# Two expert-choice MoE layers around a phase-scan attention layer

A Trainium2 kernel in raw Bass, and a series of changes to it. Each change is traced through the code, then its result is given.

The kernel runs an expert-choice feed-forward layer, an attention layer built on a phase scan, and a second feed-forward layer over 2048 tokens. In `ffn_dve` the router probabilities are formed, a digit-by-digit search finds each expert's threshold for 256 tokens, and ranks turn the picks into token indices. GpSimd gathers token rows from DRAM and scatters gated outputs back with an accumulating DMA, while Tensor, Scalar and Vector carry eight experts through `take`, `evacuate`, `fc1`, `fc2` and `output`. PSUM is split into `quad`, four banks in one tensor, and four single banks `bank[0]` to `bank[3]`. Each engine runs its own queue, and named semaphores, one set per feed-forward layer, order the queues; `Chain.link` makes an engine wait for its own last result.

## The inputs

The reference program's inputs, by name, type and shape:

~~~text
L0_attn_x: float32 [4, 512, 128]
L0_attn_attn_W: float32 [128, 256]
L0_attn_attn_b: float32 [256]
L0_attn_freq_W: float32 [256, 64]
L0_attn_freq_b: float32 [64]
L0_attn_out_W: float32 [128, 128]
L0_attn_out_b: float32 [128]
L0_attn_proj_W: float32 [128, 128]
L0_attn_proj_b: float32 [128]
L0_attn_identity: float32 [128]
L0_ffn_norm_weight: float32 [128]
L0_ffn_router_w: float32 [8, 128]
L0_ffn_router_b: float32 [8]
L0_ffn_fc1_w: float32 [8, 512, 128]
L0_ffn_fc1_b: float32 [8, 512]
L0_ffn_fc2_w: float32 [8, 128, 512]
L0_ffn_fc2_b: float32 [8, 128]
~~~

## The kernel

This version passes the check below. Parts that the changes do not touch are left out, as marked.

~~~python
from contextlib import ExitStack
import numpy as np
import concourse.bass as bass
from concourse import mybir
BATCHES, SEQ, C = 4, 512, 128
P = 128
TOKENS = BATCHES * SEQ
TILES = TOKENS // P
TPB = SEQ // P
EXPERTS, FF = 8, 512
CAP = TOKENS // EXPERTS
FT = FF // P
CT = CAP // P
NF = 64
STEPS = (SEQ - 1).bit_length()
PAD = SEQ // 2
ROW = C + EXPERTS
BLOB = FF + FT * C + FT
LN_EPS, RMS_EPS, MM_EPS, GATE_EPS = 1e-5, 1e-5, 1e-6, 1e-9
PER_TURN = float(1.0 / (2.0 * np.pi))
ROUND = 1.5 * 2.0**23
TWO_PI = 6.283185
DIGITS = 8
SHIFTS = [26, 22, 18, 14, 10, 6, 2, 0]
SEGS = P // EXPERTS
ALU = mybir.AluOpType
ACT = mybir.ActivationFunctionType
# ... lines 28 to 31 left out
X = mybir.AxisListType.X
CF = {}
# ... lines 34 to 36 left out
CF_WIDTH = sum(w for _, w in CF.values())
# ... lines 38 to 60 left out
    def __init__(self, eng, sem):
        self.eng, self.sem, self.n, self.base = eng, sem, 0, 0
    def mark(self, ins):
        ins.then_inc(self.sem, 1)
        self.n += 1
    def wait(self):
        self.eng.wait_ge(self.sem, self.base + self.n)
    def link(self, ins):
        self.mark(ins)
        self.wait()
def build(nc, x, attn_w, attn_b, freq_w, freq_b, out_w, out_b, proj_w, proj_b, identity,
          norm_w, router_wt, router_b, blob, fc2_b, const_f, const_i, out):
    ctx = ExitStack()
    with ctx:
        def sb(name, shape, dt=F32):
            return ctx.enter_context(nc.sbuf_tensor(name, shape, dt))
        def sem(name):
            return ctx.enter_context(nc.semaphore(name))
        rows_dram = [nc.dram_tensor(f"rows{k}", [TOKENS, ROW], F32, kind="Internal").ap() for k in range(2)]
        acc_dram = [nc.dram_tensor(f"acc{k}", [TOKENS, C], F32, kind="Internal").ap() for k in range(2)]
        cf = sb("cf", [P, CF_WIDTH])
        ci = sb("ci", [P, 2 * DIGITS], I32)
        def at_const(name):
            return CF[name][0], CF[name][0] + CF[name][1]
        def const(name):
            return cf[:, slice(*at_const(name))]
        ident = const("ident")
# ... lines 88 to 96 left out
        router_bias = sb("router_bias", [P, EXPERTS])
        normed_t = sb("normed_t", [P, 2, SEQ])
        logits = sb("logits", [P, TILES, EXPERTS])
        expd = sb("expd", [P, TILES, EXPERTS])
        tok_max = sb("tok_max", [P, TILES])
        tok_sum = sb("tok_sum", [P, TILES])
        tok_rec = sb("tok_rec", [P, TILES])
        prob_et = sb("prob_et", [P, EXPERTS, TILES])
        prob_wide = sb("prob_wide", [P, TILES, EXPERTS, SEGS])
        prefix = sb("prefix", [P, 1], I32)
        cand = sb("cand", [P, 1], I32)
        digit = sb("digit", [P, 1], I32)
        passing = sb("passing", [P, 1])
        enough = sb("enough", [P, 1], BF16)
        prob_all = sb("prob_all", [P, BATCHES, SEQ])
        compared = sb("compared", [P, TOKENS], BF16)
        prob_t = sb("prob_t", [P, P])
        above = sb("above", [P, P])
        equal = sb("equal", [P, P])
        equal_rank = sb("equal_rank", [P, P])
        picked_eq = sb("picked_eq", [P, P])
        picked = sb("picked", [P, P])
        rank = sb("rank", [P, P])
        ranks_bf = sb("ranks_bf", [P, 2, P], BF16)
        tile_cnt = sb("tile_cnt", [P, 3])
        allowed = sb("allowed", [P, 1])
        picked_end = sb("picked_end", [P, 1])
# ... lines 124 to 165 left out
        quad = ctx.enter_context(nc.psum_tensor("quad", [P, 4, SEQ], F32))
        bank = [ctx.enter_context(nc.psum_tensor(f"bank{i}", [P, SEQ], F32)) for i in range(4)]
        s_const = sem("s_const")
        s_x = [sem(f"s_x{b}") for b in range(BATCHES)]
        s_wts = sem("s_wts")
        s_zeros = sem("s_zeros")
        s_fc2_bias = sem("s_fc2_bias")
        s_expert = [sem(f"s_expert{e}") for e in range(EXPERTS)]
        s_pool = sem("s_pool")
        s_setup = sem("s_setup")
        s_attn_setup = sem("s_attn_setup")
        s_out = sem("s_out")
        s_dve = sem("s_dve")
        ffn = []
        for k in range(2):
            f = {}
            for n in ("normed", "normed_act", "shift", "norm_ps", "norm_t", "logit", "centred", "exp", "prob",
                      "prob_et", "prob_ps", "prob_t", "wide", "cand_ps", "prob_all", "enough", "digit_ps", "cnt", "cnt_ps",
                      "pcnt", "pcnt_ps", "owner", "rank_ps", "token_act", "token", "gates", "gsum_ps", "rows",
                      "take_ps", "take_t", "hid_ps", "hid", "y_ps", "y", "acc", "res",
                      *(f"taken{e}" for e in range(EXPERTS)),
                      *(f"back{b}" for b in range(BATCHES))):
                f[n] = sem(f"s{k}_{n}")
            ffn.append(f)
        a_shift = sem("a_shift")
        a_normed = sem("a_normed")
        a_normed_act = sem("a_normed_act")
        a_norm_ps = sem("a_norm_ps")
        a_norm_t = sem("a_norm_t")
        a_qv_ps = sem("a_qv_ps")
# ... lines 196 to 212 left out
        def _(sp):
# ... lines 214 to 220 left out
            sp.dma_start(router_bias[:, :], router_b.rearrange("(a e) -> a e", a=1).to_broadcast([P, EXPERTS]))\
              .then_inc(s_const, 16)
            sp.dma_start(attn_w_sb[:, :], attn_w).then_inc(s_wts, 16)
            sp.dma_start(attn_b_sb[:, :], attn_b).then_inc(s_wts, 16)
            sp.dma_start(freq_in[:, :, :], freq_w.rearrange("(h p) n -> p h n", p=P)).then_inc(s_wts, 16)
            sp.dma_start(out_w_sb[:, :], out_w).then_inc(s_wts, 16)
            sp.dma_start(proj_w_sb[:, :], proj_w).then_inc(s_wts, 16)
            sp.dma_start(ident_col[:, :], identity.rearrange("(p a) -> p a", a=1)).then_inc(s_wts, 16)
            for half in range(2):
                sp.dma_start(rows3[:, 0, half * NF:(half + 1) * NF],
                             freq_b.rearrange("(a n) -> a n", a=1).to_broadcast([3, NF])).then_inc(s_wts, 16)
            for n, b in enumerate((out_b, proj_b)):
                sp.dma_start(rows3[:, 1 + n, :], b.rearrange("(a n) -> a n", a=1).to_broadcast([3, C]))\
                  .then_inc(s_wts, 16)
            for k in range(2):
                f = ffn[k]
                sp.wait_ge(f["prob"], 1)
                sp.dma_start(rows_dram[k].rearrange("(t p) n -> p t n", p=P), normed[:, :, :]).then_inc(f["rows"], 16)
                if k == 0:
                    sp.dma_start(fc2_bias[:, :, :].rearrange("p e c -> p (e c)"),
                                 fc2_b.rearrange("(a e) c -> a (e c)", a=1).to_broadcast([P, EXPERTS * C]))\
                      .then_inc(s_fc2_bias, 16)
                    for e in range(EXPERTS):
                        sp.dma_start(weights[:, e, :], blob_e[e, :, :]).then_inc(s_expert[e], 16)
# ... lines 245 to 253 left out
            sp.wait_ge(s_out, 16 * BATCHES)
        def attention_setup(chain):
            g = nc.gpsimd
            chain.eng.wait_ge(s_const, 16 * 5)
            chain.eng.wait_ge(s_wts, 16 * 10)
            g.tensor_copy(q[:, :, 0:PAD], ident_col[:, :].rearrange("p (a b) -> p a b", a=1)
                          .to_broadcast([P, BATCHES, PAD])).then_inc(s_attn_setup, 1)
            for d in range(2):
                g.tensor_scalar(freq_sb[:, :, d, :], freq_in[:, :, :], PER_TURN, None, ALU.mult)\
                    .then_inc(s_attn_setup, 1)
            chain.link(g.tensor_scalar(rows3[:, 0, :], rows3[:, 0, :], PER_TURN, None, ALU.mult))
            chain.link(g.tensor_tensor(rows3[:, 0, :], rows3[:, 0, :], cf[0:3, slice(*at_const("quarter"))], ALU.add))
            rest = rows3[:, :, :].rearrange("p a c -> p (a c)")
            for n in range(3):
                chain.link(g.tensor_copy(parts3[:, n, :], rest))
                if n < 2:
                    chain.link(g.tensor_tensor(rest3[:, n, :], rest, parts3[:, n, :], ALU.subtract))
                    rest = rest3[:, n, :]
            third = cf[0:3, slice(*at_const("third"))]
            for n in range(3):
                chain.link(g.tensor_scalar(pick3[:, n, :], parts3[:, n, :], third[:, n:n + 1], None, ALU.mult))
            chain.link(g.tensor_tensor(pick3[:, 0, :], pick3[:, 0, :], pick3[:, 1, :], ALU.add))
            g.tensor_tensor(bias3[:, :, :].rearrange("p a c -> p (a c)"), pick3[:, 0, :], pick3[:, 2, :], ALU.add)\
                .then_inc(s_attn_setup, 1)
        @block.gpsimd
        def _(pool):
# ... lines 280 to 288 left out
            def gather(f, k, e):
                pool.wait_ge(f["token"], e // 2 + 1)
                for c in range(CT):
                    n = e * CT + c
                    nc.gpsimd.indirect_dma_start(
                        out=taken[:, e, c, :], out_offset=None, in_=rows_dram[k],
                        in_offset=bass.IndirectOffsetOnAxis(ap=token_i[:, n:n + 1], axis=0))\
                      .then_inc(f[f"taken{e}"], 16)
            def scatter(f, k, e):
                pool.wait_ge(f["acc"], 16 * BATCHES + 32 * e)
                pool.wait_ge(f["y"], e + 1)
                for c in range(CT):
                    n = e * CT + c
                    nc.gpsimd.indirect_dma_start(
                        out=acc_dram[k], out_offset=bass.IndirectOffsetOnAxis(ap=token_i[:, n:n + 1], axis=0),
                        in_=y_gated[:, e % 4, c, :], in_offset=None, compute_op=ALU.add).then_inc(f["acc"], 16)
            for k in range(2):
                f = ffn[k]
                pool.wait_ge(f["rows"], 16)
                ahead = EXPERTS
                for e in range(ahead):
                    gather(f, k, e)
                for e in range(EXPERTS):
                    scatter(f, k, e)
                    if e + ahead < EXPERTS:
                        gather(f, k, e + ahead)
        @block.scalar
        def _(act):
            def normalise_odd(b, ready):
                for g in range(b * TPB + 1, (b + 1) * TPB, 2):
                    ins = nc.scalar.activation(normed[:, g, 0:C], xres[:, g, :], ACT.Identity,
                                               bias=shift_by[:, g:g + 1], scale=newton[:, 1, g:g + 1])
                ins.then_inc(ready, 1)
            def ffn_act(k):
                f = ffn[k]
                nc.scalar.preload_act_table(ACT.Exp)
                act.wait_ge(f["shift"], 1)
                normalise_odd(0, f["normed_act"])
                normalise_odd(1, f["normed_act"])
                if k == 0:
                    act.wait_ge(s_const, 16 * 5)
                for b in range(BATCHES):
                    act.wait_ge(f["norm_ps"], b + 1)
                    if b >= 2:
                        act.wait_ge(f["logit"], b - 1)
                    nc.scalar.activation(normed_t[:, b % 2, :], bank[b % 2][:, :], ACT.Copy, scale=norm_col[:, 0:1])\
                      .then_inc(f["norm_t"], 1)
                    if b < 2:
                        normalise_odd(b + 2, f["normed_act"])
                act.wait_ge(f["centred"], 1)
                nc.scalar.activation(expd[:, :, :], logits[:, :, :], ACT.Exp).then_inc(f["exp"], 1)
                act.wait_ge(f["prob"], 1)
                for b in range(BATCHES):
                    tiles = slice(b * TPB, (b + 1) * TPB)
                    nc.scalar.activation(
                        prob_wide[:, tiles, :, :],
                        normed[:, tiles, C:ROW].rearrange("p t (e a) -> p t e a", a=1)
                        .to_broadcast([P, TPB, EXPERTS, SEGS]), ACT.Copy).then_inc(f["wide"], 1)
                for b in range(BATCHES):
                    act.wait_ge(f["cand_ps"], b + 1)
                    nc.scalar.activation(prob_all[:, b, :], quad[:, b, :], ACT.Copy).then_inc(f["prob_all"], 1)
                act.wait_ge(f["prob_ps"], 1)
                nc.scalar.activation(prob_t[:, :], bank[0][:, 0:P], ACT.Copy).then_inc(f["prob_t"], 1)
                act.wait_ge(f["rank_ps"], 4)
                for m in range(2 * CT):
                    n = TILES - 2 * CT + m
                    nc.scalar.activation(before[:, n, 0:P - 1], quad[:, 3, m * P:(m + 1) * P - 1], ACT.Sign,
                                         bias=const("half")[:, m % CT:m % CT + 1], scale=-1.0,
                                         accum_out=token_in[:, n:n + 1])
                nc.scalar.activation(token_f[:, TILES - 2 * CT:TILES],
                                     quad[:, 3, :].rearrange("p (m t) -> p m t", t=P)[:, :, P - 1], ACT.Copy)\
                    .then_inc(f["token_act"], 1)
                for e in range(EXPERTS):
                    for half in range(2):
                        act.wait_ge(f["hid_ps"], 2 * e + half + 1)
                        for t in range(2):
                            ft = 2 * half + t
# ... lines 366 to 370 left out
            nc.scalar.preload_act_table(ACT.Sin)
            act.wait_ge(a_shift, 1)
            normalise_odd(0, a_normed_act)
            normalise_odd(1, a_normed_act)
            for b in range(BATCHES):
                act.wait_ge(a_norm_ps, b + 1)
                if b >= 2:
                    act.wait_ge(a_qv_ps, b - 1)
                nc.scalar.activation(normed_t[:, b % 2, :], bank[b % 2][:, :], ACT.Copy).then_inc(a_norm_t, 1)
                if b < 2:
                    normalise_odd(b + 2, a_normed_act)
                act.wait_ge(a_qv_ps, b + 1)
                nc.scalar.activation(q[:, b, PAD:PAD + SEQ], bank[2][:, :], ACT.Identity,
                                     bias=attn_b_sb[:, 0:1])
                nc.scalar.activation(v[:, b, :], bank[3][:, :], ACT.Identity,
                                     bias=attn_b_sb[:, 1:2]).then_inc(a_qv, 1)
            def copy_q(b, u):
                act.wait_ge(a_qt, u + 1)
                nc.scalar.activation(q[:, b, PAD:PAD + SEQ], bank[b % 2][:, :], ACT.Copy).then_inc(a_q, 1)
            def sines(b, u):
                act.wait_ge(a_frac, u + 1)
                nc.scalar.activation(waves[:, b % 2, :], frac[:, b % 2, :], ACT.Sin, scale=-TWO_PI)\
                  .then_inc(a_waves, 1)
            def whole_turns(b, u):
                act.wait_ge(a_f, u + 1)
                nc.scalar.activation(turns[:, b % 2, :], quad[:, b % 2, :], ACT.Copy, bias=ROUND).then_inc(a_turns, 1)
            for u in range(BATCHES):
                if u >= 3:
# ... lines 399 to 415 left out
        def _(dve):
            chain = Chain(dve, s_dve)
            link = chain.link
            def token_stats(b):
                for g in range(b * TPB, (b + 1) * TPB):
                    chain.mark(nc.vector.bn_stats(stats[:, g, :], xres[:, g, :]))
                chain.wait()
                for g in range(b * TPB, (b + 1) * TPB):
                    chain.mark(nc.vector.bn_aggr(mv[:, g, :], stats[:, g, :]))
            def inverse_root(mul, add, ready):
                val, y, y2 = newton[:, 0, :], newton[:, 1, :], newton[:, 2, :]
                link(nc.vector.tensor_scalar(val, mv[:, :, 1], mul, add, ALU.mult, ALU.add))
                link(nc.vector.tensor_scalar(y.bitcast(I32), val.bitcast(I32), -0.5, 1597463007.0,
                                             ALU.mult, ALU.add))
                for _ in range(3):
                    link(nc.vector.tensor_tensor(y2, y, y, ALU.mult))
                    link(nc.vector.scalar_tensor_tensor(newton_b[:, :], y2, -0.5, val, ALU.mult, ALU.mult))
                    link(nc.vector.scalar_tensor_tensor(y, newton_b[:, :], 1.5, y, ALU.add, ALU.mult))
                nc.vector.scalar_tensor_tensor(shift_by[:, :], mv[:, :, 0], -1.0, y, ALU.mult, ALU.mult)\
                    .then_inc(ready, 1)
            def normalise_even(ready):
                for b in range(BATCHES):
                    for g in range(b * TPB, (b + 1) * TPB, 2):
                        ins = nc.vector.tensor_scalar(normed[:, g, 0:C], xres[:, g, :], mv[:, g, 0:1],
                                                      newton[:, 1, g:g + 1], ALU.subtract, ALU.mult)
                    ins.then_inc(ready, 1)
            def over_tiles(a):
                return a.rearrange("p (t a) -> p t a", a=1).to_broadcast([P, TILES, EXPERTS])
            def ffn_dve(k):
# ... lines 445 to 447 left out
                normalise_even(f["normed"])
                dve.wait_ge(f["logit"], BATCHES)
                link(nc.vector.tensor_tensor(
                    logits[:, :, :], bank[2][:, 0:P].rearrange("p (t e) -> p t e", e=EXPERTS),
                    router_bias[:, :].rearrange("p (a e) -> p a e", a=1).to_broadcast([P, TILES, EXPERTS]), ALU.add))
                link(nc.vector.tensor_reduce(tok_max[:, :], logits[:, :, :], X, ALU.max))
                nc.vector.tensor_tensor(logits[:, :, :], logits[:, :, :], over_tiles(tok_max[:, :]),
                                        ALU.subtract).then_inc(f["centred"], 1)
                dve.wait_ge(f["exp"], 1)
                link(nc.vector.tensor_reduce(tok_sum[:, :], expd[:, :, :], X, ALU.add))
                link(nc.vector.reciprocal(tok_rec[:, :], tok_sum[:, :]))
                nc.vector.tensor_tensor(normed[:, :, C:ROW], expd[:, :, :], over_tiles(tok_rec[:, :]),
                                        ALU.mult).then_inc(f["prob"], 1)
                nc.vector.tensor_tensor(
                    prob_et[:, :, :], expd[:, :, :].rearrange("p t e -> p e t"),
                    tok_rec[:, :].rearrange("p (a t) -> p a t", a=1).to_broadcast([P, EXPERTS, TILES]),
                    ALU.mult).then_inc(f["prob_et"], 1)
                link(nc.vector.memset(prefix[:, :], 0))
                dve.wait_ge(f["prob_all"], BATCHES)
                link(nc.vector.tensor_tensor(cand[:, :], prefix[:, :], ci[:, 0:1], ALU.bitwise_or))
                for d in range(DIGITS):
                    link(nc.vector.tensor_scalar(compared[:, :], prob_all[:, :, :].rearrange("p a b -> p (a b)"),
                                                 cand[:, :].bitcast(F32), None, ALU.is_ge, ALU.add,
                                                 accum_out=passing[:, :]))
                    nc.vector.tensor_scalar(enough[:, :], passing[:, :], float(CAP), None, ALU.is_ge)\
                        .then_inc(f["enough"], 1)
                    last = d == DIGITS - 1
                    if not last:
                        link(nc.vector.tensor_tensor(cand[:, :], prefix[:, :], ci[:, d + 1:d + 2], ALU.bitwise_or))
                    dve.wait_ge(f["digit_ps"], d + 1)
                    link(nc.vector.tensor_scalar(digit[:, :], bank[1][:, 0:1], -1.0, None, ALU.add))
                    shift = ci[:, DIGITS + d:DIGITS + d + 1]
                    if not last:
                        chain.mark(nc.vector.scalar_tensor_tensor(cand[:, :], digit[:, :], shift, cand[:, :],
                                                                  ALU.logical_shift_left, ALU.bitwise_or))
                    link(nc.vector.scalar_tensor_tensor(prefix[:, :], digit[:, :], shift, prefix[:, :],
                                                        ALU.logical_shift_left, ALU.bitwise_or))
                thr = prefix[:, :].bitcast(F32)
                dve.wait_ge(f["prob_t"], 1)
                chain.mark(nc.vector.tensor_scalar(above[:, :], prob_t[:, :], thr, None, ALU.is_gt, ALU.add,
                                                   accum_out=tile_cnt[:, 0:1]))
                nc.vector.tensor_scalar(equal[:, :], prob_t[:, :], thr, None, ALU.is_equal, ALU.add,
                                        accum_out=tile_cnt[:, 1:2]).then_inc(f["cnt"], 1)
                dve.wait_ge(f["cnt"], 1)
                link(nc.vector.tensor_tensor_scan(equal_rank[:, :], equal[:, :], equal[:, :], 0.0,
                                                  ALU.add, ALU.bypass))
                dve.wait_ge(f["cnt_ps"], 1)
                link(nc.vector.tensor_scalar(allowed[:, :], bank[1][:, 8:9], -1.0, float(CAP), ALU.mult, ALU.add))
                link(nc.vector.tensor_tensor(allowed[:, :], allowed[:, :], bank[1][:, 9:10], ALU.subtract))
                link(nc.vector.scalar_tensor_tensor(picked_eq[:, :], equal_rank[:, :], allowed[:, :], equal[:, :],
                                                    ALU.is_le, ALU.mult))
                nc.vector.scalar_tensor_tensor(picked[:, :], picked_eq[:, :], 1.0, above[:, :], ALU.mult, ALU.add,
                                               accum_out=tile_cnt[:, 2:3]).then_inc(f["pcnt"], 1)
                dve.wait_ge(f["pcnt"], 1)
                nc.vector.tensor_tensor(gates_t[:, :], prob_t[:, :], picked[:, :], ALU.mult).then_inc(f["gates"], 1)
                link(nc.vector.tensor_tensor_scan(rank[:, :], picked[:, :], picked[:, :], 0.0, ALU.add, ALU.bypass))
                dve.wait_ge(f["pcnt_ps"], 1)
                first_slot = bank[1][:, 16:17]
                for par in range(2):
# ... lines 507 to 510 left out
                nc.vector.scalar_tensor_tensor(owner[:, :], const("slot"), first_slot, own[:, :],
                                               ALU.is_ge, ALU.mult).then_inc(f["owner"], 1)
                for n in range(4):
                    cols = slice(4 * n, 4 * n + 4)
                    if n < 3:
                        dve.wait_ge(f["rank_ps"], n + 1)
                        ranks = quad[:, n, :].rearrange("p (m t) -> p m t", t=P)
                        chain.mark(nc.vector.tensor_copy(token_f[:, cols], ranks[:, :, P - 1]))
# ... lines 519 to 524 left out
                    else:
                        dve.wait_ge(f["token_act"], 1)
                        link(nc.vector.tensor_scalar(token_in[:, cols], token_in[:, cols], 0.5, (P - 1) / 2,
                                                     ALU.mult, ALU.add))
                    nc.vector.tensor_tensor(token_i[:, cols], token_f[:, cols], token_in[:, cols],
                                            ALU.add).then_inc(f["token"], 1)
                dve.wait_ge(f["gsum_ps"], 1)
                link(nc.vector.tensor_scalar(gate_cap[:, :], bank[3][:, 0:TILES], GATE_EPS, None, ALU.max))
                link(nc.vector.reciprocal(gate_rec[:, :], gate_cap[:, :]))
                link(nc.vector.tensor_scalar(gate_sum[:, :], gate_rec[:, :], 0.5, None, ALU.mult))
                def evacuate(e):
                    dve.wait_ge(f["take_ps"], e + 1)
                    nc.vector.tensor_scalar(taken_t[:, e % 2, :], bank[e % 2][:, 0:CAP], norm_col[:, 0:1], None,
                                            ALU.mult).then_inc(f["take_t"], 1)
                def output(e):
                    dve.wait_ge(f["y_ps"], e + 1)
                    if e >= 4:
                        dve.wait_ge(f["acc"], 16 * BATCHES + 32 * (e - 3))
                    link(nc.vector.tensor_tensor(
                        y_sum[:, e % 2, :, :], bank[2 + e % 2][:, 0:CAP].rearrange("p (a c) -> p a c", a=CT),
                        fc2_bias[:, e, :].rearrange("p (a c) -> p a c", a=1).to_broadcast([P, CT, C]), ALU.add))
                    for c in range(CT):
                        ins = nc.vector.tensor_scalar(y_gated[:, e % 4, c, :], y_sum[:, e % 2, c, :],
                                                      taken[:, e, c, C + e:C + e + 1], None, ALU.mult)
                    ins.then_inc(f["y"], 1)
                if k == 0:
                    dve.wait_ge(s_fc2_bias, 16)
                evacuate(0)
                for e in range(1, EXPERTS):
                    evacuate(e)
                    if e >= 2:
                        output(e - 2)
                output(EXPERTS - 2)
                output(EXPERTS - 1)
            def residual(k, b):
                f = ffn[k]
                dve.wait_ge(f[f"back{b}"], 16)
                for g in range(b * TPB, (b + 1) * TPB):
                    ins = nc.vector.scalar_tensor_tensor(xres[:, g, :], acc_sb[:, g, :], gate_sum[:, g:g + 1],
                                                         xres[:, g, :], ALU.mult, ALU.add)
                    if g < (b + 1) * TPB - 1:
                        chain.mark(ins)
                ins.then_inc(f["res"], 1)
                dve.wait_ge(f["res"], b + 1)
            for b in range(BATCHES):
                dve.wait_ge(s_x[b], 16)
                token_stats(b)
            dve.wait_ge(s_const, 16 * 5)
            nc.vector.tensor_copy(ranks_bf[:, :, P - 1], const("base"))
            nc.vector.tensor_copy(same_bf[:, :], const("same")).then_inc(s_setup, 1)
            ffn_dve(0)
            for b in range(BATCHES):
                residual(0, b)
                token_stats(b)
            chain.wait()
            inverse_root(1.0, LN_EPS, a_shift)
            normalise_even(a_normed)
            def fractions(b, u, first=False):
                dve.wait_ge(a_turns, u + 1)
                if not first:
                    dve.wait_ge(a_waves, u - 1)
                nc.vector.scalar_tensor_tensor(frac[:, b % 2, :], turns[:, b % 2, :], -ROUND, quad[:, b % 2, :],
                                               ALU.add, ALU.subtract).then_inc(a_frac, 1)
            def unit_norm(b, u, first=False):
                z = quad[:, 2 + b % 2, :].rearrange("p (t c) -> p t c", c=C)
                dve.wait_ge(a_z, u + 1)
                link(nc.vector.tensor_reduce(z_max[:, b % 2, :], z, X, ALU.max, apply_absolute_value=True))
                link(nc.vector.tensor_scalar(z_max[:, b % 2, :], z_max[:, b % 2, :], MM_EPS, None, ALU.add))
                link(nc.vector.reciprocal(z_rec[:, b % 2, :], z_max[:, b % 2, :]))
                if not first:
                    dve.wait_ge(a_qt, u - 1)
                nc.vector.tensor_tensor(
                    q_tok[:, b % 2, :, :], z,
                    z_rec[:, b % 2, :].rearrange("p (t a) -> p t a", a=1).to_broadcast([P, TPB, C]),
                    ALU.mult).then_inc(a_qtok, 1)
            for u in range(BATCHES):
                fractions(u, u, first=u < 2)
# ... lines 602 to 614 left out
            def add_projected(b):
                dve.wait_ge(a_proj, b + 1)
                link(nc.vector.tensor_tensor(
                    xres[:, b * TPB:(b + 1) * TPB, :], bank[2 + b % 2][:, :].rearrange("p (t c) -> p t c", c=C),
                    xres[:, b * TPB:(b + 1) * TPB, :], ALU.add))
                token_stats(b)
            for b in range(BATCHES):
                dve.wait_ge(a_q, units - BATCHES + b + 1)
                if b >= 2:
                    dve.wait_ge(a_proj, b - 1)
                nc.vector.tensor_tensor(gated[:, b % 2, :], q[:, b, PAD:PAD + SEQ], v[:, b, :],
                                        ALU.mult).then_inc(a_gated, 1)
                if b >= 1:
                    add_projected(b - 1)
# ... lines 629 to 633 left out
        def _(pe):
            def transposes(b, ready, ps_free=None):
                for t in range(TPB):
                    ins = nc.tensor.transpose(bank[b % 2][:, t * P:(t + 1) * P], normed[:, b * TPB + t, 0:C], ident)
                ins.then_inc(ready, 1)
            def ffn_pe(k):
                f = ffn[k]
                def logit_tiles(b):
                    pe.wait_ge(f["norm_t"], b + 1)
                    for t in range(TPB):
                        g = b * TPB + t
                        ins = nc.tensor.matmul(bank[2][:, g * EXPERTS:(g + 1) * EXPERTS],
                                               normed_t[:, b % 2, t * P:(t + 1) * P], router_sb[:, :],
                                               start=True, stop=True)
                    ins.then_inc(f["logit"], 1)
# ... lines 649 to 651 left out
                    transposes(b, f["norm_ps"])
                    if b >= 1:
                        logit_tiles(b - 1)
                logit_tiles(BATCHES - 1)
                pe.wait_ge(f["prob_et"], 1)
                nc.tensor.transpose(bank[0][:, 0:P], prob_et[:, :, :].rearrange("p e t -> p (e t)"), ident)\
                    .then_inc(f["prob_ps"], 1)
                for b in range(BATCHES):
                    pe.wait_ge(f["wide"], b + 1)
                    for t in range(TPB):
                        ins = nc.tensor.transpose(quad[:, b, t * P:(t + 1) * P],
                                                  prob_wide[:, b * TPB + t, :, :].rearrange("p e j -> p (e j)"), ident)
                    ins.then_inc(f["cand_ps"], 1)
                for d in range(DIGITS):
                    pe.wait_ge(f["enough"], d + 1)
                    nc.tensor.matmul(bank[1][:, 0:1], same_bf[:, :], enough[:, :], start=True, stop=True)\
                        .then_inc(f["digit_ps"], 1)
                pe.wait_ge(f["cnt"], 1)
                nc.tensor.matmul(bank[1][:, 8:9], const("same"), tile_cnt[:, 0:1], start=True, stop=True)
                nc.tensor.matmul(bank[1][:, 9:10], const("below"), tile_cnt[:, 1:2], start=True, stop=True)\
                    .then_inc(f["cnt_ps"], 1)
                pe.wait_ge(f["pcnt"], 1)
                nc.tensor.matmul(bank[1][:, 16:17], const("below"), tile_cnt[:, 2:3], start=True, stop=True)\
                    .then_inc(f["pcnt_ps"], 1)
                pe.wait_ge(f["gates"], 1)
                nc.tensor.matmul(bank[3][:, 0:TILES], gates_t[:, :], const("tile_of"), start=True, stop=True)\
                    .then_inc(f["gsum_ps"], 1)
                pe.wait_ge(f["owner"], 1)
# ... lines 680 to 688 left out
                def take(e):
                    pe.wait_ge(f[f"taken{e}"], 32)
                    for c in range(CT):
                        ins = nc.tensor.transpose(bank[e % 2][:, c * P:(c + 1) * P], taken[:, e, c, 0:C], ident)
                    ins.then_inc(f["take_ps"], 1)
                def fc1(e):
                    pe.wait_ge(f["take_t"], e + 1)
                    if k == 0:
                        pe.wait_ge(s_expert[e], 16)
                    for ft in range(FT):
                        ins = nc.tensor.matmul(quad[:, 2 * (e % 2) + ft // 2, (ft % 2) * CAP:(ft % 2 + 1) * CAP],
                                               weights[:, e, ft * P:(ft + 1) * P], taken_t[:, e % 2, :],
                                               start=True, stop=True)
                        if ft % 2:
                            ins.then_inc(f["hid_ps"], 1)
                def fc2(e):
                    if e >= 2:
                        pe.wait_ge(f["y"], e - 1)
                    for c in range(CT):
                        for ft in range(FT):
                            if c == 0 and ft % 2 == 0:
                                pe.wait_ge(f["hid"], 2 * e + ft // 2 + 1)
                            ins = nc.tensor.matmul(bank[2 + e % 2][:, c * P:(c + 1) * P],
                                                   hidden[:, e % 2, ft, c * P:(c + 1) * P],
                                                   weights[:, e, FF + ft * C:FF + (ft + 1) * C],
                                                   start=ft == 0, stop=ft == FT - 1)
                    ins.then_inc(f["y_ps"], 1)
                pe.wait_ge(f["token"], 4)
                take(0)
                for e in range(EXPERTS):
# ... lines 719 to 738 left out
            def phases(b, u, shift, first=False):
# ... lines 740 to 749 left out
                nc.tensor.matmul(f_ps, freq_sb[:, 0, :, :].rearrange("p d n -> p (d n)"),
                                 q[:, b, bass.ds(PAD - shift, SEQ)], start=False, stop=False)
                nc.tensor.matmul(f_ps, bias3[:, 0, :], ones3[:, :], start=False, stop=True).then_inc(a_f, 1)
            def row_bias(dst, which):
                nc.tensor.matmul(dst, ones3[:, 0:P], bias3[:, which:which + 1, :].to_broadcast([3, TPB, C]),
                                 start=True, stop=False)
            def scanned(b, u, first=False):
                pe.wait_ge(a_waves, u + 1)
                if not first:
                    pe.wait_ge(a_qtok, u - 1)
                z_ps = quad[:, 2 + b % 2, :]
                for t in range(TPB):
                    nc.tensor.matmul(z_ps[:, t * P:(t + 1) * P], waves[:, b % 2, t * P:(t + 1) * P], out_w_sb[:, :],
                                     start=t == 0, stop=False, skip_group_check=True)
                nc.tensor.matmul(z_ps, ones3[:, 0:P], bias3[:, 1:2, :].to_broadcast([3, TPB, C]),
                                 start=False, stop=True, skip_group_check=True).then_inc(a_z, 1)
            def back(b, u, first=False):
                pe.wait_ge(a_qtok, u + 1)
                if not first:
                    pe.wait_ge(a_q, u - 1)
                for t in range(TPB):
                    ins = nc.tensor.transpose(bank[b % 2][:, t * P:(t + 1) * P], q_tok[:, b % 2, t, :], ident)
                ins.then_inc(a_qt, 1)
            pe.wait_ge(s_attn_setup, 4)
            for u in range(BATCHES):
                phases(u, u, 1, first=True)
# ... lines 776 to 799 left out
_INS = ["x", "attn_w", "attn_b", "freq_w", "freq_b", "out_w", "out_b", "proj_w", "proj_b", "identity",
        "norm_w", "router_wt", "router_b", "blob", "fc2_b", "const_f", "const_i"]
def kernel(L0_attn_x, L0_attn_attn_W, L0_attn_attn_b, L0_attn_freq_W, L0_attn_freq_b, L0_attn_out_W, L0_attn_out_b,
# ... lines 803 to 817 left out
    for name, a in zip(_INS, data):
        a = np.ascontiguousarray(a)
        arrays[f"in_{name}"] = a
        args.append(nc.dram_tensor(f"in_{name}", a.shape, mybir.dt.from_np(a.dtype), kind="ExternalInput").ap())
    out = nc.dram_tensor("out", (BATCHES, SEQ, C), F32, kind="ExternalOutput").ap()
# ... lines 823 to 826 left out
~~~

## The check

Each version is built for the chip and then run in the instruction-level simulator with its race detector on. The run must end, and the outputs must be finite and agree with the reference within bounds. A version can fail by a data race (a PSUM bank conflict among them), a semaphore race, a deadlock, NaN or inf, wrong values, a read of memory that it has not written, or a refusal by the build. The simulator fills memory that was never written with NaN and refuses most reads of bytes that still belong to an earlier tile.

## Change 1, to the kernel above

~~~diff
--- before.py
+++ after.py
@@ -463,10 +463,10 @@
                     tok_rec[:, :].rearrange("p (a t) -> p a t", a=1).to_broadcast([P, EXPERTS, TILES]),
                     ALU.mult).then_inc(f["prob_et"], 1)
                 link(nc.vector.memset(prefix[:, :], 0))
-                dve.wait_ge(f["prob_all"], BATCHES)
+                dve.wait_ge(f["cand_ps"], 1)
                 link(nc.vector.tensor_tensor(cand[:, :], prefix[:, :], ci[:, 0:1], ALU.bitwise_or))
                 for d in range(DIGITS):
-                    link(nc.vector.tensor_scalar(compared[:, :], prob_all[:, :, :].rearrange("p a b -> p (a b)"),
+                    link(nc.vector.tensor_scalar(compared[:, :], quad[:, :, :].rearrange("p a b -> p (a b)"),
                                                  cand[:, :].bitcast(F32), None, ALU.is_ge, ALU.add,
                                                  accum_out=passing[:, :]))
                     nc.vector.tensor_scalar(enough[:, :], passing[:, :], float(CAP), None, ALU.is_ge)\
~~~

The change makes the threshold search in `ffn_dve` compare against `quad` directly instead of `prob_all`, and waits for `cand_ps` at 1 in place of `prob_all` at `BATCHES`. Two things are to be checked: whether the wait on `cand_ps` covers the transposes into all four banks of `quad`, and whether the Vector reads of `quad` stay apart from the Scalar copies out of the same banks.

`quad` is `[P, 4, SEQ]` in F32, so each `quad[:, b, :]` holds 512 × 4 = 2048 bytes per partition, one PSUM bank. On the Tensor queue `ins.then_inc(f["cand_ps"], 1)` stands inside the batch loop, after the four transposes of one batch. The count climbs to 4, and a value of 1 says only that `quad[:, 0, :]` is written. The comparison reads all four banks behind that 1, so the writes of batches 1 to 3 are not covered.

The Scalar queue still holds `nc.scalar.activation(prob_all[:, b, :], quad[:, b, :], ACT.Copy)`, whose b = 0 trip also waits for `cand_ps` at 1. One increment thus releases both that copy and the Vector path to the d = 0 comparison. The replaced wait was on `prob_all`, the count that the copies raise.

The Trainium skill's PSUM page counts two engines reading one bank and quadrant at once as a collision. The comparison's access starts in `quad[:, 0, :]`, the bank of that Scalar copy, so this pair is met ahead of the uncovered writes in the other banks.

Verdict: it fails with a data race.

Result: the version failed with a data race.

~~~text
PsumBankConflict: PSUM bank conflict (core 0): DVE READ(quad) and the earlier Activation READ(quad) both use PSUM bank 0, partitions 0-31, and nothing orders them: the earlier instruction is Activation instruction #18 and engine DVE is only synchronized with Activation instructions through #14. Two engines may not access one 2048-byte PSUM bank within the same 32-partition quadrant at the same time, reads included and whether or not their bytes overlap (here partitions 0-127 on Activation and 0-127 on DVE): the bank is one single-ported RAM per partition and the hardware does not arbitrate. On trn2 the NEFF runs to completion and NRT reports TRAINIUM_NC_ERROR_TYPE_PSUM_COLLISION (NRT_EXEC_COMPLETED_WITH_ERR, code 1004), a colliding read can return corrupted data and a colliding Activation or DVE write is mostly dropped; measured for every pairing of a PE write, an Activation read or write and a DVE read or write in one block, clean across quadrants and across banks. Order the two with a semaphore wait, or put them on different banks. (neuron-cc's scheduler fences such pairs, in a pass concourse does not run; Tile serializes the accesses to each PSUM bank.)
[cut]
~~~

## Change 2, to the kernel above

~~~diff
--- before.py
+++ after.py
@@ -108,7 +108,6 @@
         digit = sb("digit", [P, 1], I32)
         passing = sb("passing", [P, 1])
         enough = sb("enough", [P, 1], BF16)
-        prob_all = sb("prob_all", [P, BATCHES, SEQ])
         compared = sb("compared", [P, TOKENS], BF16)
         prob_t = sb("prob_t", [P, P])
         above = sb("above", [P, P])
@@ -180,7 +179,7 @@
         for k in range(2):
             f = {}
             for n in ("normed", "normed_act", "shift", "norm_ps", "norm_t", "logit", "centred", "exp", "prob",
-                      "prob_et", "prob_ps", "prob_t", "wide", "cand_ps", "prob_all", "enough", "digit_ps", "cnt", "cnt_ps",
+                      "prob_et", "prob_ps", "prob_t", "wide", "cand_ps", "enough", "digit_ps", "cnt", "cnt_ps",
                       "pcnt", "pcnt_ps", "owner", "rank_ps", "token_act", "token", "gates", "gsum_ps", "rows",
                       "take_ps", "take_t", "hid_ps", "hid", "y_ps", "y", "acc", "res",
                       *(f"taken{e}" for e in range(EXPERTS)),
@@ -305,7 +304,7 @@
             for k in range(2):
                 f = ffn[k]
                 pool.wait_ge(f["rows"], 16)
-                ahead = EXPERTS
+                ahead = 4
                 for e in range(ahead):
                     gather(f, k, e)
                 for e in range(EXPERTS):
@@ -344,9 +343,6 @@
                         prob_wide[:, tiles, :, :],
                         normed[:, tiles, C:ROW].rearrange("p t (e a) -> p t e a", a=1)
                         .to_broadcast([P, TPB, EXPERTS, SEGS]), ACT.Copy).then_inc(f["wide"], 1)
-                for b in range(BATCHES):
-                    act.wait_ge(f["cand_ps"], b + 1)
-                    nc.scalar.activation(prob_all[:, b, :], quad[:, b, :], ACT.Copy).then_inc(f["prob_all"], 1)
                 act.wait_ge(f["prob_ps"], 1)
                 nc.scalar.activation(prob_t[:, :], bank[0][:, 0:P], ACT.Copy).then_inc(f["prob_t"], 1)
                 act.wait_ge(f["rank_ps"], 4)
@@ -463,10 +459,10 @@
                     tok_rec[:, :].rearrange("p (a t) -> p a t", a=1).to_broadcast([P, EXPERTS, TILES]),
                     ALU.mult).then_inc(f["prob_et"], 1)
                 link(nc.vector.memset(prefix[:, :], 0))
-                dve.wait_ge(f["prob_all"], BATCHES)
+                dve.wait_ge(f["cand_ps"], 1)
                 link(nc.vector.tensor_tensor(cand[:, :], prefix[:, :], ci[:, 0:1], ALU.bitwise_or))
                 for d in range(DIGITS):
-                    link(nc.vector.tensor_scalar(compared[:, :], prob_all[:, :, :].rearrange("p a b -> p (a b)"),
+                    link(nc.vector.tensor_scalar(compared[:, :], quad[:, :, :].rearrange("p a b -> p (a b)"),
                                                  cand[:, :].bitcast(F32), None, ALU.is_ge, ALU.add,
                                                  accum_out=passing[:, :]))
                     nc.vector.tensor_scalar(enough[:, :], passing[:, :], float(CAP), None, ALU.is_ge)\
@@ -661,7 +657,7 @@
                     for t in range(TPB):
                         ins = nc.tensor.transpose(quad[:, b, t * P:(t + 1) * P],
                                                   prob_wide[:, b * TPB + t, :, :].rearrange("p e j -> p (e j)"), ident)
-                    ins.then_inc(f["cand_ps"], 1)
+                ins.then_inc(f["cand_ps"], 1)
                 for d in range(DIGITS):
                     pe.wait_ge(f["enough"], d + 1)
                     nc.tensor.matmul(bank[1][:, 0:1], same_bf[:, :], enough[:, :], start=True, stop=True)\
@@ -702,8 +698,6 @@
                         if ft % 2:
                             ins.then_inc(f["hid_ps"], 1)
                 def fc2(e):
-                    if e >= 2:
-                        pe.wait_ge(f["y"], e - 1)
                     for c in range(CT):
                         for ft in range(FT):
                             if c == 0 and ft % 2 == 0:
~~~

The change removes `prob_all` and its copies, searches `quad` directly behind one `cand_ps` increment, sets `ahead` to 4, and drops the wait on `y` in `fc2`. Two things are to be checked: whether the single `cand_ps` increment covers all four banks of `quad`, and whether `output(e - 2)` has read `bank[2 + e % 2]` before `fc2(e)` writes it.

`ins.then_inc(f["cand_ps"], 1)` now follows the batch loop and sits on the last of 4 × 4 = 16 transposes. The Trainium skill's TensorE page describes a transpose as a matmul in transpose mode and says that matmuls complete in program order. A count of 1 therefore means that all four banks of `quad` are written, and the first place holds.

`bank[2 + e % 2]` alternates, so `fc2(7)` writes `bank[3]`, which `output(5)` reads in its `y_sum` addition. At e = 7 Vector issues `evacuate(7)` and then `output(5)`, which also waits for `acc` at 64 + 32 × 2 = 128. `fc2(7)` opens with a wait for `hid` at 15. That count comes from `fc1(7)` through `hid_ps`, and `fc1(7)` waited for `take_t` at 8, which is `evacuate(7)`.

This chain ends just short of the addition in `output(5)`, and no `evacuate` follows `evacuate(7)`. The deleted wait asked for `y` at 6, the increment that ends `output(5)`. Tensor can now write `bank[3]` while Vector still reads it, a PSUM collision.

Verdict: it fails with a data race.

Result: the version failed with a data race.

~~~text
PsumBankConflict: PSUM bank conflict (core 0): PE WRITE(bank3) and the earlier DVE READ(bank3) both use PSUM bank 7, partitions 0-31, and nothing orders them: the earlier instruction is DVE instruction #170 and engine PE is only synchronized with DVE instructions through #169. Two engines may not access one 2048-byte PSUM bank within the same 32-partition quadrant at the same time, reads included and whether or not their bytes overlap (here partitions 0-127 on DVE and 0-127 on PE): the bank is one single-ported RAM per partition and the hardware does not arbitrate. On trn2 the NEFF runs to completion and NRT reports TRAINIUM_NC_ERROR_TYPE_PSUM_COLLISION (NRT_EXEC_COMPLETED_WITH_ERR, code 1004), a colliding read can return corrupted data and a colliding Activation or DVE write is mostly dropped; measured for every pairing of a PE write, an Activation read or write and a DVE read or write in one block, clean across quadrants and across banks. Order the two with a semaphore wait, or put them on different banks. (neuron-cc's scheduler fences such pairs, in a pass concourse does not run; Tile serializes the accesses to each PSUM bank.)
[cut]
~~~

## Change 3, to the kernel above

~~~diff
--- before.py
+++ after.py
@@ -108,7 +108,6 @@
         digit = sb("digit", [P, 1], I32)
         passing = sb("passing", [P, 1])
         enough = sb("enough", [P, 1], BF16)
-        prob_all = sb("prob_all", [P, BATCHES, SEQ])
         compared = sb("compared", [P, TOKENS], BF16)
         prob_t = sb("prob_t", [P, P])
         above = sb("above", [P, P])
@@ -180,7 +179,7 @@
         for k in range(2):
             f = {}
             for n in ("normed", "normed_act", "shift", "norm_ps", "norm_t", "logit", "centred", "exp", "prob",
-                      "prob_et", "prob_ps", "prob_t", "wide", "cand_ps", "prob_all", "enough", "digit_ps", "cnt", "cnt_ps",
+                      "prob_et", "prob_ps", "prob_t", "wide", "cand_ps", "enough", "digit_ps", "cnt", "cnt_ps",
                       "pcnt", "pcnt_ps", "owner", "rank_ps", "token_act", "token", "gates", "gsum_ps", "rows",
                       "take_ps", "take_t", "hid_ps", "hid", "y_ps", "y", "acc", "res",
                       *(f"taken{e}" for e in range(EXPERTS)),
@@ -305,7 +304,7 @@
             for k in range(2):
                 f = ffn[k]
                 pool.wait_ge(f["rows"], 16)
-                ahead = EXPERTS
+                ahead = 4
                 for e in range(ahead):
                     gather(f, k, e)
                 for e in range(EXPERTS):
@@ -344,9 +343,6 @@
                         prob_wide[:, tiles, :, :],
                         normed[:, tiles, C:ROW].rearrange("p t (e a) -> p t e a", a=1)
                         .to_broadcast([P, TPB, EXPERTS, SEGS]), ACT.Copy).then_inc(f["wide"], 1)
-                for b in range(BATCHES):
-                    act.wait_ge(f["cand_ps"], b + 1)
-                    nc.scalar.activation(prob_all[:, b, :], quad[:, b, :], ACT.Copy).then_inc(f["prob_all"], 1)
                 act.wait_ge(f["prob_ps"], 1)
                 nc.scalar.activation(prob_t[:, :], bank[0][:, 0:P], ACT.Copy).then_inc(f["prob_t"], 1)
                 act.wait_ge(f["rank_ps"], 4)
@@ -463,10 +459,10 @@
                     tok_rec[:, :].rearrange("p (a t) -> p a t", a=1).to_broadcast([P, EXPERTS, TILES]),
                     ALU.mult).then_inc(f["prob_et"], 1)
                 link(nc.vector.memset(prefix[:, :], 0))
-                dve.wait_ge(f["prob_all"], BATCHES)
+                dve.wait_ge(f["cand_ps"], 1)
                 link(nc.vector.tensor_tensor(cand[:, :], prefix[:, :], ci[:, 0:1], ALU.bitwise_or))
                 for d in range(DIGITS):
-                    link(nc.vector.tensor_scalar(compared[:, :], prob_all[:, :, :].rearrange("p a b -> p (a b)"),
+                    link(nc.vector.tensor_scalar(compared[:, :], quad[:, :, :].rearrange("p a b -> p (a b)"),
                                                  cand[:, :].bitcast(F32), None, ALU.is_ge, ALU.add,
                                                  accum_out=passing[:, :]))
                     nc.vector.tensor_scalar(enough[:, :], passing[:, :], float(CAP), None, ALU.is_ge)\
@@ -548,7 +544,7 @@
                                                       taken[:, e, c, C + e:C + e + 1], None, ALU.mult)
                     ins.then_inc(f["y"], 1)
                 if k == 0:
-                    dve.wait_ge(s_fc2_bias, 16)
+                    attention_setup()
                 evacuate(0)
                 for e in range(1, EXPERTS):
                     evacuate(e)
@@ -566,6 +562,26 @@
                         chain.mark(ins)
                 ins.then_inc(f["res"], 1)
                 dve.wait_ge(f["res"], b + 1)
+            def attention_setup():
+                dve.wait_ge(s_wts, 16 * 10)
+                for h in range(2):
+                    for d in range(2):
+                        nc.vector.tensor_scalar(freq_sb[:, h, d, :], freq_in[:, h, :], PER_TURN, None, ALU.mult)
+                link(nc.vector.tensor_scalar(rows3[:, 0, :], rows3[:, 0, :], PER_TURN, None, ALU.mult))
+                link(nc.vector.tensor_tensor(rows3[:, 0, :], rows3[:, 0, :], const("quarter")[0:3, :], ALU.add))
+                rows_flat = rows3[:, :, :].rearrange("p a c -> p (a c)")
+                link(nc.vector.tensor_copy(parts3[:, 0, :], rows_flat))
+                link(nc.vector.tensor_tensor(rest3[:, 0, :], rows_flat, parts3[:, 0, :], ALU.subtract))
+                link(nc.vector.tensor_copy(parts3[:, 1, :], rest3[:, 0, :]))
+                link(nc.vector.tensor_tensor(rest3[:, 1, :], rest3[:, 0, :], parts3[:, 1, :], ALU.subtract))
+                link(nc.vector.tensor_copy(parts3[:, 2, :], rest3[:, 1, :]))
+                third = const("third")
+                link(nc.vector.tensor_scalar(pick3[:, 0, :], parts3[:, 0, :], third[0:3, 0:1], None, ALU.mult))
+                link(nc.vector.scalar_tensor_tensor(pick3[:, 1, :], parts3[:, 1, :], third[0:3, 1:2], pick3[:, 0, :],
+                                                    ALU.mult, ALU.add))
+                nc.vector.scalar_tensor_tensor(bias3[:, :, :].rearrange("p a c -> p (a c)"), parts3[:, 2, :],
+                                               third[0:3, 2:3], pick3[:, 1, :], ALU.mult, ALU.add)\
+                    .then_inc(s_attn_setup, 1)
             for b in range(BATCHES):
                 dve.wait_ge(s_x[b], 16)
                 token_stats(b)
@@ -661,7 +677,7 @@
                     for t in range(TPB):
                         ins = nc.tensor.transpose(quad[:, b, t * P:(t + 1) * P],
                                                   prob_wide[:, b * TPB + t, :, :].rearrange("p e j -> p (e j)"), ident)
-                    ins.then_inc(f["cand_ps"], 1)
+                ins.then_inc(f["cand_ps"], 1)
                 for d in range(DIGITS):
                     pe.wait_ge(f["enough"], d + 1)
                     nc.tensor.matmul(bank[1][:, 0:1], same_bf[:, :], enough[:, :], start=True, stop=True)\
~~~

The change removes `prob_all`, searches `quad` directly, sets `ahead` to 4, and calls a new Vector `attention_setup` where the wait on `s_fc2_bias` stood. Two things are to be checked: whether `fc2_bias` has landed before `output` reads it, and whether `rows3`, `parts3` and `bias3` are free of unordered accesses by the GpSimd `attention_setup`.

The DMA into `fc2_bias` adds 16 to `s_fc2_bias`, and `output` reads the tensor behind its own waits on `y_ps` and, from expert 4 on, `acc`. The deleted `dve.wait_ge(s_fc2_bias, 16)` joined the two, and the one DMA semaphore that the new function waits for is `s_wts`. That read is first reached in `output(0)`, after `evacuate(2)`.

GpSimd's `attention_setup` scales `rows3[:, 0, :]` in place and fills `parts3` and `bias3`, released by `s_const` and by `s_wts` at 160. Vector waits for the same 160, ten DMAs of 16, which says nothing about GpSimd's progress. These tensors are unordered, and `rows3` could take `PER_TURN` twice on a chip.

Ahead of them Vector writes `freq_sb[:, h, d, :]` four times, straight after its wait. GpSimd writes the same bytes in `g.tensor_scalar(freq_sb[:, :, d, :], freq_in[:, :, :], PER_TURN, None, ALU.mult)`, signalled on `s_attn_setup`, for which this function does not wait. Both store the same product, so this pair alone would not harm a chip, but it is an unordered double write and the first one met.

Verdict: it fails with a data race.

Result: the version failed with a data race.

~~~text
RaceCondition: Single-core race (core 0)
WRITE(freq_sb) without proper synchronization with prior op WRITE(freq_sb) which is Pool instruction #17, but this WRITE is only synchronized with Pool instructions through #6.
Prior Instruction I-119 :  PL TensorScalarPtr out=[dt.float32@freq_sb_set:[[256, 128], [128, 2], [1, 64]]] in=[dt.float32@freq_in_set:[[128, 128], [1, 128]], 0.15915494309189535] op0=AluOpType.mult reverse0=False op1=AluOpType.bypass reverse1=False apply_transpose=False is_tensor_scalar_addr=False is_scalar_tensor_tensor=False is_tensor_tensor_scan=False negate_second_output=False  update:S[s_attn_setup]++1
[cut]
~~~

## Change 4, to the kernel above

~~~diff
--- before.py
+++ after.py
@@ -180,7 +180,7 @@
         for k in range(2):
             f = {}
             for n in ("normed", "normed_act", "shift", "norm_ps", "norm_t", "logit", "centred", "exp", "prob",
-                      "prob_et", "prob_ps", "prob_t", "wide", "cand_ps", "prob_all", "enough", "digit_ps", "cnt", "cnt_ps",
+                      "prob_et", "prob_ps", "prob_t", "wide", "cand_ps", "enough", "digit_ps", "cnt", "cnt_ps",
                       "pcnt", "pcnt_ps", "owner", "rank_ps", "token_act", "token", "gates", "gsum_ps", "rows",
                       "take_ps", "take_t", "hid_ps", "hid", "y_ps", "y", "acc", "res",
                       *(f"taken{e}" for e in range(EXPERTS)),
@@ -344,9 +344,6 @@
                         prob_wide[:, tiles, :, :],
                         normed[:, tiles, C:ROW].rearrange("p t (e a) -> p t e a", a=1)
                         .to_broadcast([P, TPB, EXPERTS, SEGS]), ACT.Copy).then_inc(f["wide"], 1)
-                for b in range(BATCHES):
-                    act.wait_ge(f["cand_ps"], b + 1)
-                    nc.scalar.activation(prob_all[:, b, :], quad[:, b, :], ACT.Copy).then_inc(f["prob_all"], 1)
                 act.wait_ge(f["prob_ps"], 1)
                 nc.scalar.activation(prob_t[:, :], bank[0][:, 0:P], ACT.Copy).then_inc(f["prob_t"], 1)
                 act.wait_ge(f["rank_ps"], 4)
@@ -463,10 +460,10 @@
                     tok_rec[:, :].rearrange("p (a t) -> p a t", a=1).to_broadcast([P, EXPERTS, TILES]),
                     ALU.mult).then_inc(f["prob_et"], 1)
                 link(nc.vector.memset(prefix[:, :], 0))
-                dve.wait_ge(f["prob_all"], BATCHES)
+                dve.wait_ge(f["cand_ps"], 1)
                 link(nc.vector.tensor_tensor(cand[:, :], prefix[:, :], ci[:, 0:1], ALU.bitwise_or))
                 for d in range(DIGITS):
-                    link(nc.vector.tensor_scalar(compared[:, :], prob_all[:, :, :].rearrange("p a b -> p (a b)"),
+                    link(nc.vector.tensor_scalar(compared[:, :], quad[:, :, :].rearrange("p a b -> p (a b)"),
                                                  cand[:, :].bitcast(F32), None, ALU.is_ge, ALU.add,
                                                  accum_out=passing[:, :]))
                     nc.vector.tensor_scalar(enough[:, :], passing[:, :], float(CAP), None, ALU.is_ge)\
@@ -661,7 +658,7 @@
                     for t in range(TPB):
                         ins = nc.tensor.transpose(quad[:, b, t * P:(t + 1) * P],
                                                   prob_wide[:, b * TPB + t, :, :].rearrange("p e j -> p (e j)"), ident)
-                    ins.then_inc(f["cand_ps"], 1)
+                ins.then_inc(f["cand_ps"], 1)
                 for d in range(DIGITS):
                     pe.wait_ge(f["enough"], d + 1)
                     nc.tensor.matmul(bank[1][:, 0:1], same_bf[:, :], enough[:, :], start=True, stop=True)\
~~~

The change drops the Scalar copies into `prob_all`, lets the digit loop read `quad` directly, and moves the `cand_ps` increment after the batch loop. Two things are to be checked: whether the one `cand_ps` increment implies that the transposes of all four batches have landed, and whether the last Vector read of `quad` comes before the Tensor engine next writes it.

The loop over `quad` issues 4 × 4 = 16 transposes, and after it `ins` is the one for b = 3, t = 3. The Trainium skill's TensorE page calls a transpose a matmul in transpose mode and says that matmuls complete in program order. When `dve.wait_ge(f["cand_ps"], 1)` passes, all 16 have landed. The semaphore belongs to `ffn[k]`, so each layer counts its own. The Scalar loop that waited for `cand_ps` up to 4 is deleted along with its copies, and Scalar's next read is `bank[0]`, a different bank from the four of `quad`.

Each of the eight comparisons that read `quad` is under `link`, so it is complete before Vector issues the `enough` instruction of that digit. Tensor waits for `enough` at d + 1, and at 8 on the last trip. During the search its matmuls go to `bank[1]`. Every later Tensor instruction, those behind `pe.wait_ge(f["owner"], 1)` and `fc1` included, stands after the wait for 8, so the last read of `quad` has finished before Tensor writes it again.

Verdict: it passes the check.

Result: the version passed the check.
